# A change to a kernel

A Trainium2 kernel in Tile for eight cores. Each change is traced through the code before it is run; then its result is given, and at the end why.

## The inputs

From the reference program:

~~~python
kernel_name = 'mk_conv_preact_d2_conv_nchw384_ef7619'
~~~

The reference program's inputs, by name, type and shape, before any split over the cores:

~~~text
x: bfloat16 [8, 384, 32, 32]
L0_conv_ln_w: bfloat16 [384]
L0_conv_ln_b: bfloat16 [384]
L0_conv_in_proj_w: bfloat16 [1536, 384]
L0_conv_conv_w: bfloat16 [768, 3]
L0_conv_conv_b: bfloat16 [768]
L0_conv_x_proj_w: bfloat16 [56, 768]
L0_conv_dt_proj_w: bfloat16 [768, 24]
L0_conv_dt_proj_b: bfloat16 [768]
L0_conv_A_log: bfloat16 [768, 16]
L0_conv_D: bfloat16 [768]
L0_conv_out_proj_w: bfloat16 [384, 768]
L0_conv_mlp_w1: bfloat16 [1536, 384]
L0_conv_mlp_b1: bfloat16 [1536]
L0_conv_mlp_w2: bfloat16 [384, 1536]
L0_conv_mlp_b2: bfloat16 [384]
L1_conv_gate_w: bfloat16 [384, 4]
L1_conv_gate_b: bfloat16 [4]
L1_conv_w1: bfloat16 [4, 384, 384]
L1_conv_b1: bfloat16 [4, 384]
L1_conv_w2: bfloat16 [4, 384, 384]
L1_conv_b2: bfloat16 [4, 384]
~~~

## The kernel

This version passes the check below. Parts that the changes do not touch are left out, as marked.

~~~python
# ... lines 1 to 4 stand in the diff
F32 = mybir.dt.float32
BF = mybir.dt.bfloat16
AF = mybir.ActivationFunctionType
ALU = mybir.AluOpType
AX = mybir.AxisListType
ET = mybir.EngineType
P = 128
CT = 3
DB = 6
NS = 16
HT = 12
L = 1024
TC = 512
NB = TC // P
def input_shard_spec():
    return {"x": (("core_a", "core_b", "hbm"), None, None, None)}
def kernel(tc, ins, outs):
    nc = tc.nc
    out = outs[0]
    with ExitStack() as es:
        es.enter_context(nc.allow_low_precision(reason="bf16 operands"))
        es.enter_context(nc.allow_non_contiguous_dma(reason="small parameter loads"))
        K = Kern(tc, ins, out, es)
        with tc.manual_schedule(engines={ET.PE, ET.Activation, ET.DVE, ET.Pool, ET.SP}):
            K.run()
class Kern:
    def __init__(self, tc, ins, out, es):
        self.tc, self.nc, self.ins, self.out, self.es = tc, tc.nc, ins, out, es
        self.cp = es.enter_context(tc.tile_pool(name="cp", bufs=1))
        self.ps = es.enter_context(tc.tile_pool(name="ps", bufs=1, space=bass.MemoryType.PSUM))
        self.dram = es.enter_context(tc.tile_pool(name="dr", bufs=1, space=bass.MemoryType.DRAM))
    def c(self, shape, dt, name, tag=None, bufs=1):
        return self.cp.tile(shape, dt, name=name, tag=tag or name, bufs=bufs)
    def g(self, dt=F32, tag="g", shape=None):
        n = 512 if dt == F32 else 1024
        bufs = {"g": 3, "b": 3, "y": 2}[tag]
        t = self.ps.tile([P, n], dt, name="ps" + tag, tag=tag, bufs=bufs)
        return t
    def act(self, out, in_, func, bias=0.0, scale=1.0):
        return self.nc.scalar.activation(out, in_, func, bias=bias, scale=scale)
    def transpose_units(self, nat, nblk_in, ncols, dst, pin=P):
        nc = self.nc
        units = []
        for k in range(ncols // P):
            for j0 in range(0, nblk_in, 8):
                jn = min(8, nblk_in - j0)
                def unit(k=k, j0=j0, jn=jn):
                    ps = self.g(BF)
                    for j in range(jn):
                        nc.tensor.transpose(
                            ps[:, j * P:(j + 1) * P], nat[:, j0 + j, k * P:(k + 1) * P], self.ident[:]
                        )
                    self.act(dst[:, k, j0 * P:(j0 + jn) * P], ps[:, 0:jn * P], AF.Copy)
                units.append(unit)
        return units
# ... lines 60 to 86 stand in the diff
        for name, n in (
            ("L0_conv_ln_w", 3), ("L0_conv_ln_b", 3), ("L0_conv_conv_b", 6), ("L0_conv_dt_proj_b", 6),
            ("L0_conv_D", 6), ("L0_conv_mlp_b1", 12), ("L0_conv_mlp_b2", 3), ("L1_conv_b1", 12),
        ):
            src = ins[name]
            if len(src.shape) == 2:
# ... lines 93 to 120 stand in the diff
        self.ones = self.c([P, P], BF, "ones")
        nc.gpsimd.memset(self.ones[:], 1.0)
        self.ident = self.c([P, P], BF, "ident")
        nc.gpsimd.affine_select(
            self.ident[:], self.ones[:], pattern=[[1, P]], compare_op=ALU.is_equal, fill=0.0,
            base=0, channel_multiplier=-1,
# ... lines 127 to 133 stand in the diff
        def col(name):
# ... lines 135 to 146 stand in the diff
        nc.vector.tensor_copy(self.w_x[:, :, 0:24], pxv[:, :, 0:24])
# ... lines 148 to 160 stand in the diff
        nc.gpsimd.affine_select(
            self.dconv[:].rearrange("p j k q -> p (j k) q"),
            cwf[:].rearrange("p j k -> p (j k)").unsqueeze(2).to_broadcast([P, DB * 3, P]),
            pattern=[[0, DB * 3], [1, P]], compare_op=ALU.is_equal, fill=0.0, base=0, channel_multiplier=-1,
        )
        self.dskip = self.c([P, DB, P], BF, "dskip")
        rD = self.vec_at["L0_conv_D"]
        nc.gpsimd.affine_select(
# ... lines 169 to 177 stand in the diff
        for k in range(CT):
            nc.vector.bn_aggr(mv[:, k, :], stats[:, k, :, :])
# ... lines 180 to 195 stand in the diff
        nc.vector.tensor_scalar(var[:], var[:], 0.0, 1e-5, op0=ALU.max, op1=ALU.add)
        sc = self.c([P, CT], F32, nm + "sc")
        self.act(sc[:], var[:], AF.Ln)
        self.act(sc[:], sc[:], AF.Exp, scale=-0.5)
        sh = self.c([P, CT], F32, nm + "sh")
        nc.vector.scalar_tensor_tensor(
# ... lines 202 to 245 stand in the diff
                ps[:], lhsT=w[:, k, col0:col0 + P], rhs=self.xn[:, k, ch * TC:(ch + 1) * TC],
# ... lines 247 to 254 stand in the diff
                pss = []
                for j in range(j0, j0 + 3):
                    ps = self.g()
                    self.mm3(ps, self.w_in, (DB + j) * P, ch)
                    pss.append(ps)
                for j, ps in zip(range(j0, j0 + 3), pss):
                    zs = self.c([P, TC], BF, "zs", tag="zs", bufs=8)
                    self.act(zs[:], ps[:], AF.Silu)
# ... lines 263 to 272 stand in the diff
            def unit(j0=j0):
                for j in range(j0, j0 + 3):
                    ps = self.g()
                    self.mm3(ps, self.w_in, j * P, ch)
                    xm = self.c([P, TC + 2], BF, "xm", tag="xm", bufs=3)
                    nc.gpsimd.tensor_copy(xm[:, 0:2], self.xtail[:, j, :])
                    self.act(xm[:, 2:TC + 2], ps[:], AF.Copy)
                    nc.gpsimd.tensor_copy(self.xtail[:, j, :], xm[:, TC:TC + 2])
                    xms[j] = xm
            units.append(unit)
            def unit(j0=j0):
                pss = []
                for j in range(j0, j0 + 3):
                    ps = self.g()
                    for k in range(3):
                        nc.tensor.matmul(
                            ps[:], lhsT=self.dconv[:, j, k, :], rhs=xms[j][:, k:k + TC], start=(k == 0), stop=(k == 2)
                        )
                    pss.append(ps)
                for j, ps in zip(range(j0, j0 + 3), pss):
                    xc = self.c([P, TC], BF, "xc", tag="xc", bufs=9)
# ... lines 294 to 322 stand in the diff
                for j in range(j0, j0 + 3):
                    ps = self.g()
                    nc.tensor.matmul(
                        ps[:], lhsT=self.w_dt[:, j * P:(j + 1) * P], rhs=self.dbc[0:24, :], start=True, stop=True
                    )
                    pss.append(ps)
                us = []
                for j, ps in zip(range(j0, j0 + 3), pss):
# ... lines 331 to 338 stand in the diff
            def unit(j0=j0):
                for j, u in zip(range(j0, j0 + 3), self.us):
                    pt = self.g(BF)
                    for tb in range(NB):
                        nc.tensor.transpose(pt[:, tb * P:(tb + 1) * P], u[:, tb * P:(tb + 1) * P], self.ident[:])
                    uT = self.c([P, NB, P], BF, "uT", tag="uT", bufs=8)
# ... lines 345 to 352 stand in the diff
        n4 = slice(q * 4, q * 4 + 4)
        dg = self.c([P, NB, 4, P], BF, "dg", tag="dg", bufs=5)
        for tb in range(NB):
            nc.gpsimd.affine_select(
                dg[:, tb, :, :], self.bt[:, tb, n4].unsqueeze(2).to_broadcast([P, 4, P]),
                pattern=[[0, 4], [1, P]], compare_op=ALU.is_equal, fill=0.0, base=0, channel_multiplier=-1,
# ... lines 359 to 365 stand in the diff
        units = []
        self.w_out = self.c([P, DB, 384], BF, "w_out")
        units += self.transpose_units(self.nat_out, CT, 768, self.w_out)
        def stage(name, src, J, cols, tag, box):
            def load():
                nat = self.c([P, J, cols], BF, "nat", tag="nat", bufs=2)
                nc.sync.dma_start(out=nat[:], in_=src)
                box.append(nat)
            return load
        def later(name, src, J, cols, tag):
            box = []
            us = [stage(name, src, J, cols, tag, box)]
            def mk(i):
                def unit():
                    if len(box) == 1:
                        w = self.c([P, cols // P, J * P], BF, name, tag=tag)
                        setattr(self, name, w)
                        box.append(self.transpose_units(box[0], J, cols, w))
                    box[1][i]()
                return unit
            n = (cols // P) * ((J + 7) // 8)
            return us + [mk(i) for i in range(n)]
        units += later("w_m1", ins["L0_conv_mlp_w1"].rearrange("(j p) c -> p j c", p=P), HT, 384, "w_m1")
        units += later("w_m2", ins["L0_conv_mlp_w2"].rearrange("(j p) c -> p j c", p=P), CT, HT * P, "w_m2")
        self.moe_units = later(
# ... lines 391 to 405 stand in the diff
            self.act(t[:], self.dt[ch, db][:], AF.Exp, scale=self.A[:, db, n:n + 1])
# ... lines 407 to 424 stand in the diff
            for tb in range(NB):
                nc.tensor.matmul(
                    pb[:, tb * P:(tb + 1) * P], lhsT=self.uT[ch, db][:, tb, :], rhs=self.diag[ch, q][:, tb, i, :],
                    start=True, stop=True,
                )
            if n % 2 == 0:
                h2 = self.c([P, 2, TC], BF, "h2", tag="h2", bufs=4)
            init = 0.0 if ch == 0 else self.state[:, db, n:n + 1]
            nc.vector.tensor_tensor_scan(
# ... lines 434 to 460 stand in the diff
        if n == 1:
            yp = self.g(tag="y")
            yps[ch, db] = yp
            nc.tensor.matmul(yp[:], lhsT=self.dskip[:, db, :], rhs=self.xc[ch, db][:], start=True, stop=False)
        yp = yps[ch, db]
        for i in range(2):
            nc.tensor.matmul(yp[:], lhsT=self.ident[:], rhs=hc[:, i, :], start=False, stop=(n == NS - 1 and i == 1))
        if n == NS - 1:
            yg = self.c([P, TC], BF, "yg", tag="yg", bufs=6)
            nc.vector.tensor_tensor(yg[:], yp[:], self.zs[ch, db][:], op=ALU.mult)
            self.yg[ch, db] = yg
    def mlp_units(self, ch, tags=("g",)):
        nc = self.nc
        s = slice(ch * TC, (ch + 1) * TC)
        units = []
# ... lines 476 to 493 stand in the diff
                    box[h0 // 6] = self.c([P, 6, TC], BF, "hid", tag="nat", bufs=2)
                pss = []
                for h in range(h0, h0 + 3):
                    ps = self.g()
                    for k in range(CT):
                        nc.tensor.matmul(
                            ps[:], lhsT=self.w_m1[:, k, h * P:(h + 1) * P], rhs=box["t1"][:, k, :],
                            start=(k == 0), stop=(k == CT - 1),
                        )
                    pss.append(ps)
                for h, ps in zip(range(h0, h0 + 3), pss):
                    self.act(box[h // 6][:, h % 6, :], ps[:], AF.Gelu, bias=self.v["L0_conv_mlp_b1"](h))
            units.append(unit)
        for k in range(CT):
            def unit(k=k):
                ps = self.g()
                for h in range(HT):
                    nc.tensor.matmul(
                        ps[:], lhsT=self.w_m2[:, h, k * P:(k + 1) * P], rhs=box[h // 6][:, h % 6, :],
                        start=(h == 0), stop=(h == HT - 1),
                    )
                nc.vector.scalar_tensor_tensor(
                    self.xt[:, k, s], ps[:], self.v["L0_conv_mlp_b2"](k), self.xt[:, k, s], op0=ALU.add, op1=ALU.add
                )
                nc.vector.bn_stats(self.st2[:, k, ch, :], self.xt[:, k, s])
            units.append(unit)
        return units
    def tail(self):
        nc, tc = self.nc, self.tc
        for u in self.mlp_units(1):
            u()
        nc.scalar.preload_act_table_set("natural_log_exp_and_others")
        sc, sh = self.gn_affine(self.st2, "g2")
        xn = self.xn
        for k in range(CT):
            nc.vector.tensor_scalar(
                xn[:, k, :], self.xt[:, k, :], sc[:, k:k + 1], sh[:, k:k + 1], op0=ALU.mult, op1=ALU.add
            )
        NT = L // P
        pg = self.g()
        for tb in range(NT):
            for k in range(CT):
                nc.tensor.matmul(
                    pg[:, tb * 4:tb * 4 + 4], lhsT=xn[:, k, tb * P:(tb + 1) * P], rhs=self.gw[:, k, :],
                    start=(k == 0), stop=False,
                )
            nc.tensor.matmul(pg[:, tb * 4:tb * 4 + 4], lhsT=self.ones[0:1, :], rhs=self.gb[:], start=False, stop=True)
        t3 = lambda nm: self.c([P, NT, 4], F32, nm)
        t2 = lambda nm: self.c([P, NT], F32, nm)
        bc = lambda a: a[:].unsqueeze(2).to_broadcast([P, NT, 4])
        sco, m = t3("sco"), t2("gmx")
        pgv = pg[:, 0:NT * 4].rearrange("p (t e) -> p t e", e=4)
        nc.vector.reduce_max(m[:], pgv, axis=AX.X)
        nc.vector.tensor_tensor(sco[:], pgv, bc(m), op=ALU.subtract)
        self.act(sco[:], sco[:], AF.Exp)
# ... lines 549 to 551 left out
        nc.vector.tensor_tensor(sco[:], sco[:], bc(sm), op=ALU.mult)
# ... lines 553 to 558 left out
        for i in range(2):
            nc.vector.reduce_max(v[i][:], sco[:], axis=AX.X)
            nc.vector.tensor_tensor(key[:], sco[:], bc(v[i]), op=ALU.is_equal)
            nc.vector.tensor_tensor(key[:], key[:], rank[:], op=ALU.mult)
            nc.vector.reduce_max(km[:], key[:], axis=AX.X)
            nc.vector.tensor_tensor(oh[:, :, i, :], key[:], bc(km), op=ALU.is_equal)
            if i == 0:
                nc.vector.scalar_tensor_tensor(
                    sco[:], oh[:, :, 0, :], -4.0, sco[:], op0=ALU.mult, op1=ALU.add
                )
        w1 = t2("w1")
        nc.vector.tensor_tensor(w1[:], v[1][:], v[0][:], op=ALU.subtract)
        self.act(w1[:], w1[:], AF.Exp)
        nc.vector.tensor_scalar(w1[:], w1[:], 1.0, None, op0=ALU.add)
# ... lines 573 to 582 left out
        with tc.collective(replica_groups=[list(range(8))], shared_outs=[allf[:]], sems=1) as cc:
# ... lines 584 to 592 left out
        pd = self.c([P, 4], F32, "pd")
        nc.vector.tensor_tensor(pd[:], pf[:, 0:4], p1[:], op=ALU.subtract)
        cT = self.c([P, NT, 4], BF, "cT")
        tmp = t3("ctmp")
        nc.vector.tensor_tensor(tmp[:], bc(w1), pd[:].unsqueeze(1).to_broadcast([P, NT, 4]), op=ALU.mult)
        nc.vector.tensor_tensor(cT[:], tmp[:], p1[:].unsqueeze(1).to_broadcast([P, NT, 4]), op=ALU.add)
        ce = self.c([4, L], BF, "ce", tag="dA", bufs=7)
        w1bc = self.c([P, L], BF, "w1bc", tag="dA", bufs=7)
        for h in range(2):
            pc = self.g()
            pw = self.g()
            for i in range(4):
                tb = h * 4 + i
                nc.tensor.matmul(pc[0:4, i * P:(i + 1) * P], lhsT=cT[:, tb, :], rhs=self.ident[:], start=True, stop=True)
                nc.tensor.matmul(
                    pw[:, i * P:(i + 1) * P], lhsT=w1b[:, tb:tb + 1].to_broadcast([P, P]), rhs=self.ident[:],
# ... lines 609 to 613 left out
        for e in range(4):
            t = self.c([P, L], BF, "cbc%d" % e, tag="cb", bufs=5)
            nc.vector.tensor_scalar(t[:], w1bc[:], pd[:, e:e + 1], p1[:, e:e + 1], op0=ALU.mult, op1=ALU.add)
            cbc.append(t)
        res = self.xt
        for h in range(2):
            s = slice(h * 512, (h + 1) * 512)
            hd = []
            for e in range(4):
                t = self.c([P, CT, 512], BF, "hd", tag="dg", bufs=5)
                hd.append(t)
                for d in range(CT):
                    ps = self.g()
                    for k in range(CT):
                        nc.tensor.matmul(
                            ps[:], lhsT=self.w_e1[:, k, (e * CT + d) * P:(e * CT + d + 1) * P], rhs=xn[:, k, s],
                            start=(k == 0), stop=(k == CT - 1),
                        )
                    self.act(t[:, d, :], ps[:], AF.Relu, bias=self.v["L1_conv_b1"](e * CT + d))
                    nc.vector.tensor_tensor(t[:, d, :], t[:, d, :], cbc[e][:, s], op=ALU.mult)
            for k in range(CT):
                ps = self.g(tag="b")
                nc.tensor.matmul(ps[:], lhsT=self.b2[:, k * P:(k + 1) * P], rhs=ce[:, s], start=True, stop=False)
# ... lines 637 to 643 left out
        for h in range(2):
            for k in range(CT):
                every = self.c([P, 8, 512], BF, "every", tag="nat", bufs=2)
                with tc.collective(replica_groups=[list(range(8))], shared_outs=[every[:]], sems=1) as cc:
# ... lines 648 to 657 left out
~~~

## The check

Each version is built for the chip and then run in the instruction-level simulator with its race detector on. The run must end, and the outputs must be finite and agree with the reference within bounds. A version can fail by a data race, a semaphore race, a deadlock, NaN or inf, wrong values, a read of memory that it has not written, or a refusal by the build. The simulator fills memory that was never written with NaN and refuses most reads of bytes that still belong to an earlier tile. Tile gives a tile its slot at its first write; tiles of one tag take their slots in the order in which the code first writes them, while other ready work may be reordered; a deadlock over slots is found when the kernel is built.

## Change 1, to the kernel above

~~~diff
--- before.py
+++ after.py
@@ -1,4 +1,5 @@
 from contextlib import ExitStack
+import ml_dtypes
 import numpy as np
 import concourse.bass as bass
 from concourse import mybir
@@ -60,27 +61,24 @@
     def run(self):
         self.load()
         self.params()
-        self.groupnorm_layernorm()
-        for u in self.prologue_units(0, z=False):
-            u()
-        z0 = self.z_units(0)
-        side0 = z0 + self.late_units() + self.prologue_units(1, z=True)
-        self.scan_all(side0)
+        sc, sh = self.groupnorm1()
+        self.layernorm0(sc, sh)
+        self.first_chunk(sc, sh)
+        self.scan_all()
         self.tail()
     def load(self):
         nc, ins = self.nc, self.ins
         self.xt = self.c([P, CT, L], BF, "xt")
         xv = ins["x"][0].rearrange("(k p) h w -> p k (h w)", p=P)
         for k in range(CT):
-            nc.sync.dma_start(out=self.xt[:, k, :], in_=xv[:, k, :])
+            (nc.sync, nc.scalar, nc.sync)[k].dma_start(out=self.xt[:, k, :], in_=xv[:, k, :])
+        grp = (np.arange(384)[:, None] // 12 == np.arange(384)[None, :] // 12)
+        gt = nc.inline_tensor(np.ascontiguousarray(grp.astype(ml_dtypes.bfloat16)), name="grpmat")
+        self.gmat = self.c([P, CT, 384], BF, "gmat")
+        nc.scalar.dma_start(out=self.gmat[:], in_=gt[:, :].rearrange("(k p) c -> p k c", p=P))
         self.nat_in = self.c([P, HT, 384], BF, "nat_in", tag="nat", bufs=2)
-        nc.scalar.dma_start(
-            out=self.nat_in[:], in_=ins["L0_conv_in_proj_w"].rearrange("(j p) c -> p j c", p=P)
-        )
-        grp = (np.arange(384)[:, None] // 12 == np.arange(384)[None, :] // 12) / 12.0
-        gt = nc.inline_tensor(np.ascontiguousarray(grp.astype(np.float32)), name="grpmat")
-        self.gmat = self.c([P, CT, 384], F32, "gmat")
-        nc.sync.dma_start(out=self.gmat[:], in_=gt[:, :].rearrange("(k p) c -> p k c", p=P))
+        wv = ins["L0_conv_in_proj_w"].rearrange("(j p) c -> p j c", p=P)
+        nc.sync.dma_start(out=self.nat_in[:, 0:6, :], in_=wv[:, 0:6, :])
         self.rows = self.c([64, P], BF, "rows")
         r = 0
         self.vec_at = {}
@@ -93,28 +91,29 @@
                 src = src.rearrange("e (k p) -> (e k) p", p=P)
             else:
                 src = src.rearrange("(k p) -> k p", p=P)
-            nc.sync.dma_start(out=self.rows[r:r + n, :], in_=src)
+            (nc.sync if r % 2 else nc.scalar).dma_start(out=self.rows[r:r + n, :], in_=src)
             self.vec_at[name] = r
             r += n
         self.nrows = r
         self.cw = self.c([P, DB, 3], BF, "cw")
-        nc.sync.dma_start(out=self.cw[:], in_=ins["L0_conv_conv_w"].rearrange("(j p) k -> p j k", p=P))
+        nc.gpsimd.dma_start(out=self.cw[:], in_=ins["L0_conv_conv_w"].rearrange("(j p) k -> p j k", p=P))
         self.nat_x = self.c([56, DB * P], BF, "nat_x")
-        nc.sync.dma_start(out=self.nat_x[:], in_=ins["L0_conv_x_proj_w"][:, :])
+        nc.gpsimd.dma_start(out=self.nat_x[:], in_=ins["L0_conv_x_proj_w"][:, :])
         self.nat_dt = self.c([P, DB, 24], BF, "nat_dt")
-        nc.sync.dma_start(out=self.nat_dt[:], in_=ins["L0_conv_dt_proj_w"].rearrange("(j p) r -> p j r", p=P))
+        nc.gpsimd.dma_start(out=self.nat_dt[:], in_=ins["L0_conv_dt_proj_w"].rearrange("(j p) r -> p j r", p=P))
         self.alog = self.c([P, DB, NS], BF, "alog")
-        nc.sync.dma_start(out=self.alog[:], in_=ins["L0_conv_A_log"].rearrange("(j p) n -> p j n", p=P))
+        nc.gpsimd.dma_start(out=self.alog[:], in_=ins["L0_conv_A_log"].rearrange("(j p) n -> p j n", p=P))
+        nc.sync.dma_start(out=self.nat_in[:, 6:12, :], in_=wv[:, 6:12, :])
         self.gw = self.c([P, CT, 4], BF, "gw")
+        self.gb = self.c([1, 4], BF, "gb")
+        self.b2 = self.c([4, 384], BF, "b2")
+        self.nat_out = self.c([P, CT, 768], BF, "nat_out", tag="nat", bufs=2)
+    def late_loads(self):
+        nc, ins = self.nc, self.ins
+        nc.sync.dma_start(out=self.nat_out[:], in_=ins["L0_conv_out_proj_w"].rearrange("(j p) d -> p j d", p=P))
         nc.sync.dma_start(out=self.gw[:], in_=ins["L1_conv_gate_w"].rearrange("(k p) e -> p k e", p=P))
-        self.gb = self.c([1, 4], BF, "gb")
         nc.sync.dma_start(out=self.gb[:], in_=ins["L1_conv_gate_b"].rearrange("(a e) -> a e", a=1))
-        self.b2 = self.c([4, 384], BF, "b2")
         nc.sync.dma_start(out=self.b2[:], in_=ins["L1_conv_b2"][:, :])
-        self.nat_out = self.c([P, CT, 768], BF, "nat_out", tag="nat", bufs=2)
-        nc.sync.dma_start(
-            out=self.nat_out[:], in_=ins["L0_conv_out_proj_w"].rearrange("(j p) d -> p j d", p=P)
-        )
     def params(self):
         nc = self.nc
         nc.scalar.preload_act_table_set("natural_log_exp_and_others")
@@ -127,7 +126,30 @@
         )
         self.inv_c = self.c([P, P], BF, "inv_c")
         nc.gpsimd.memset(self.inv_c[:], 1.0 / P)
-        pv = self.g(BF)
+        self.eps = self.c([P, 1], F32, "eps")
+        nc.gpsimd.memset(self.eps[:], 1e-5)
+        self.w_x = self.c([P, DB, 64], BF, "w_x")
+        nc.gpsimd.memset(self.w_x[:], 0.0)
+        self.xtail = self.c([P, DB, 2], BF, "xtail")
+        nc.gpsimd.memset(self.xtail[:], 0.0)
+        self.state = self.c([P, DB, NS], BF, "state")
+        self.st1 = self.c([P, CT, 2, 6], F32, "st1")
+        for k in range(CT):
+            for h in range(2):
+                nc.vector.bn_stats(self.st1[:, k, h, :], self.xt[:, k, h * 512:(h + 1) * 512])
+        self.w_in = self.c([P, CT, HT * P], BF, "w_in", tag="w_in")
+        for k in range(CT):
+            self.w_in_unit(k, 0)
+    def w_in_unit(self, k, half):
+        ps = self.g(BF, tag=("g", "b")[half])
+        for j in range(6):
+            self.nc.tensor.transpose(
+                ps[:, j * P:(j + 1) * P], self.nat_in[:, half * 6 + j, k * P:(k + 1) * P], self.ident[:]
+            )
+        self.act(self.w_in[:, k, half * 768:half * 768 + 768], ps[:, 0:768], AF.Copy)
+    def params2(self):
+        nc = self.nc
+        pv = self.g(BF, tag="y")
         nc.tensor.transpose(pv[:, 0:self.nrows], self.rows[0:self.nrows, :], self.ident[0:self.nrows, 0:self.nrows])
         self.vec = self.c([P, 64], F32, "vec")
         nc.vector.tensor_copy(self.vec[:, 0:self.nrows], pv[:, 0:self.nrows])
@@ -135,12 +157,7 @@
             r = self.vec_at[name]
             return lambda k: self.vec[:, r + k:r + k + 1]
         self.v = {n: col(n) for n in self.vec_at}
-        self.w_in = self.c([P, CT, HT * P], BF, "w_in", tag="w_in")
-        for u in self.transpose_units(self.nat_in, HT, 384, self.w_in):
-            u()
-        self.w_x = self.c([P, DB, 64], BF, "w_x")
-        nc.gpsimd.memset(self.w_x[:], 0.0)
-        px = self.g(BF)
+        px = self.g(BF, tag="y")
         for j in range(DB):
             nc.tensor.transpose(px[:, j * 56:(j + 1) * 56], self.nat_x[:, j * P:(j + 1) * P], self.ident[0:56, 0:56])
         pxv = px[:, 0:DB * 56].rearrange("p (j r) -> p j r", j=DB)
@@ -148,13 +165,13 @@
         nc.vector.tensor_copy(self.w_x[:, :, 48:64], pxv[:, :, 24:40])
         nc.vector.tensor_copy(self.w_x[:, :, 32:48], pxv[:, :, 40:56])
         self.w_dt = self.c([24, DB * P], BF, "w_dt")
-        pd = self.g(BF)
+        pd = self.g(BF, tag="y")
         for j in range(DB):
             nc.tensor.transpose(pd[0:24, j * P:(j + 1) * P], self.nat_dt[:, j, :], self.ident[:])
         nc.vector.tensor_copy(self.w_dt[:], pd[0:24, 0:DB * P])
         self.A = self.c([P, DB, NS], F32, "A")
         self.act(self.A[:], self.alog[:], AF.Exp)
-        nc.vector.tensor_scalar(self.A[:], self.A[:], -1.0, None, op0=ALU.mult)
+        nc.gpsimd.tensor_scalar(self.A[:], self.A[:], -1.0, None, op0=ALU.mult)
         self.dconv = self.c([P, DB, 3, P], BF, "dconv")
         cwf = self.c([P, DB, 3], F32, "cwf")
         nc.gpsimd.tensor_copy(cwf[:], self.cw[:])
@@ -169,9 +186,6 @@
             self.dskip[:], self.vec[:, rD:rD + DB].unsqueeze(2).to_broadcast([P, DB, P]),
             pattern=[[0, DB], [1, P]], compare_op=ALU.is_equal, fill=0.0, base=0, channel_multiplier=-1,
         )
-        self.xtail = self.c([P, DB, 2], BF, "xtail")
-        nc.vector.memset(self.xtail[:], 0.0)
-        self.state = self.c([P, DB, NS], BF, "state")
     def gn_affine(self, stats, nm):
         nc = self.nc
         mv = self.c([P, CT, 2], F32, nm + "mv")
@@ -180,16 +194,21 @@
         sq = self.c([P, CT, 1], F32, nm + "sq")
         nc.vector.tensor_tensor(sq[:], mv[:, :, 0:1], mv[:, :, 0:1], op=ALU.mult)
         nc.vector.tensor_tensor(mv[:, :, 1:2], mv[:, :, 1:2], sq[:], op=ALU.add)
-        pg = self.g()
+        mh = self.c([P, CT, 2, 2], BF, nm + "mh")
+        nc.vector.tensor_copy(mh[:, :, 0, :], mv[:])
+        nc.vector.tensor_tensor(mh[:, :, 1, :], mv[:], mh[:, :, 0, :], op=ALU.subtract)
+        pg = self.g(tag="y")
         for ko in range(CT):
-            ks = [k for k in range(CT) if abs(k - ko) <= 1]
-            for i, k in enumerate(ks):
+            ks = [(k, i) for k in range(CT) if abs(k - ko) <= 1 for i in range(2)]
+            for i, (k, part) in enumerate(ks):
                 nc.tensor.matmul(
-                    pg[:, ko * 2:ko * 2 + 2], lhsT=self.gmat[:, k, ko * P:(ko + 1) * P], rhs=mv[:, k, :],
+                    pg[:, ko * 2:ko * 2 + 2], lhsT=self.gmat[:, k, ko * P:(ko + 1) * P], rhs=mh[:, k, part, :],
                     start=(i == 0), stop=(i == len(ks) - 1),
                 )
         gm = self.c([P, CT, 2], F32, nm + "gm")
-        nc.vector.tensor_copy(gm[:], pg[:, 0:CT * 2].rearrange("p (k s) -> p k s", s=2))
+        nc.vector.tensor_scalar(
+            gm[:], pg[:, 0:CT * 2].rearrange("p (k s) -> p k s", s=2), 1.0 / 12.0, None, op0=ALU.mult
+        )
         nc.vector.tensor_tensor(sq[:], gm[:, :, 0:1], gm[:, :, 0:1], op=ALU.mult)
         var = self.c([P, CT], F32, nm + "var")
         nc.vector.tensor_tensor(var[:].unsqueeze(2), gm[:, :, 1:2], sq[:], op=ALU.subtract)
@@ -202,44 +221,128 @@
             sh[:].unsqueeze(2), gm[:, :, 0:1], -1.0, sc[:].unsqueeze(2), op0=ALU.mult, op1=ALU.mult
         )
         return sc, sh
-    def groupnorm_layernorm(self):
-        nc = self.nc
-        st = self.c([P, CT, 2, 6], F32, "st1")
-        for k in range(CT):
-            for h in range(2):
-                nc.vector.bn_stats(st[:, k, h, :], self.xt[:, k, h * 512:(h + 1) * 512])
-        sc, sh = self.gn_affine(st, "g1")
+    def groupnorm1(self):
+        r = self.gn_affine(self.st1, "g1")
         self.xn = self.c([P, CT, L], BF, "xn")
+        return r
+    def ln_norm(self, h, sc, sh):
+        s = slice(h * 512, (h + 1) * 512)
+        for k in range(CT):
+            self.nc.vector.tensor_scalar(
+                self.xn[:, k, s], self.xt[:, k, s], sc[:, k:k + 1], sh[:, k:k + 1], op0=ALU.mult, op1=ALU.add
+            )
+        pm = self.g(tag="y")
+        for k in range(CT):
+            self.nc.tensor.matmul(pm[:], lhsT=self.inv_c[:], rhs=self.xn[:, k, s], start=(k == 0), stop=(k == 2))
+        return pm
+    def ln_center(self, h, k, pm, sq, pool):
+        s = slice(h * 512, (h + 1) * 512)
+        d = self.c([P, 512], BF, "lnd", tag="yg", bufs=6)
+        self.nc.vector.scalar_tensor_tensor(
+            d[:], pm[:], -1.0 / 3.0, self.xn[:, k, s], op0=ALU.mult, op1=ALU.add
+        )
+        if pool:
+            self.nc.gpsimd.tensor_tensor(sq[:, k, :], d[:], d[:], op=ALU.mult)
+        else:
+            self.act(sq[:, k, :], d[:], AF.Square)
+        return d
+    def ln_rstd(self, sq):
+        pe = self.g(tag="y")
+        for k in range(CT):
+            self.nc.tensor.matmul(pe[:], lhsT=self.inv_c[:], rhs=sq[:, k, :], start=(k == 0), stop=(k == 2))
+        v = self.c([P, 512], F32, "lnv", tag="dA", bufs=7)
+        self.act(v[:], pe[:], AF.Ln, bias=self.eps[:], scale=1.0 / 3.0)
+        rs = self.c([P, 512], BF, "lnr", tag="yg", bufs=6)
+        self.act(rs[:], v[:], AF.Exp, scale=-0.5)
+        return rs
+    def ln_out(self, h, ds, rs):
+        s = slice(h * 512, (h + 1) * 512)
+        nc = self.nc
+        for k in range(CT):
+            nc.vector.tensor_tensor(ds[k][:], ds[k][:], rs[:], op=ALU.mult)
+        for k in range(CT):
+            nc.vector.tensor_scalar(
+                self.xn[:, k, s], ds[k][:], self.v["L0_conv_ln_w"](k), self.v["L0_conv_ln_b"](k),
+                op0=ALU.mult, op1=ALU.add,
+            )
+    def layernorm0(self, sc, sh):
         sq = self.c([P, CT, 512], BF, "xsq", tag="scr", bufs=1)
-        for h in range(2):
-            s = slice(h * 512, (h + 1) * 512)
-            for k in range(CT):
-                nc.vector.tensor_scalar(
-                    self.xn[:, k, s], self.xt[:, k, s], sc[:, k:k + 1], sh[:, k:k + 1], op0=ALU.mult, op1=ALU.add
+        pm = self.ln_norm(0, sc, sh)
+        ds = [self.ln_center(0, k, pm, sq, False) for k in range(CT)]
+        rs = self.ln_rstd(sq)
+        self.params2()
+        self.ln_out(0, ds, rs)
+    def first_chunk(self, sc, sh):
+        nc = self.nc
+        self.xc, self.dt, self.uT, self.diag, self.Cb, self.zs, self.cd, self.bt = ({} for _ in range(8))
+        xms, ds1 = [], []
+        sq1 = self.c([P, CT, 512], BF, "xsq", tag="scr", bufs=1)
+        for j in range(DB):
+            ps = self.g(tag=("g", "b")[j // 3])
+            self.mm3(ps, self.w_in, j * P, 0)
+            if j == 0:
+                pm1 = self.ln_norm(1, sc, sh)
+            if j % 2 == 0:
+                ds1.append(self.ln_center(1, j // 2, pm1, sq1, True))
+            xm = self.c([P, TC + 2], BF, "xm0", tag="xm", bufs=3) if j < 3 else self.c([P, TC + 2], BF, "xm0", tag="u", bufs=3)
+            nc.gpsimd.tensor_copy(xm[:, 0:2], self.xtail[:, j, :])
+            if j % 2:
+                nc.vector.tensor_copy(xm[:, 2:TC + 2], ps[:])
+            else:
+                self.act(xm[:, 2:TC + 2], ps[:], AF.Copy)
+            nc.gpsimd.tensor_copy(self.xtail[:, j, :], xm[:, TC:TC + 2])
+            xms.append(xm)
+        rs1 = self.ln_rstd(sq1)
+        for j in range(DB):
+            ps = self.g(tag=("g", "b")[j // 3])
+            for k in range(3):
+                nc.tensor.matmul(ps[:], lhsT=self.dconv[:, j, k, :], rhs=xms[j][:, k:k + TC], start=(k == 0), stop=(k == 2))
+            xc = self.c([P, TC], BF, "xc", tag="xc", bufs=9)
+            self.act(xc[:], ps[:], AF.Silu, bias=self.v["L0_conv_conv_b"](j))
+            self.xc[0, j] = xc
+        self.dbc_unit(0, evac=nc.vector.tensor_copy)
+        self.ln_out(1, ds1, rs1)
+        for j in range(DB):
+            ps = self.g(tag=("g", "b")[j // 3])
+            nc.tensor.matmul(ps[:], lhsT=self.w_dt[:, j * P:(j + 1) * P], rhs=self.dbc[0:24, :], start=True, stop=True)
+            dt = self.c([P, TC], BF, "dt", tag="dt", bufs=8)
+            self.act(dt[:], ps[:], AF.Softplus, bias=self.v["L0_conv_dt_proj_b"](j))
+            self.dt[0, j] = dt
+        for j in range(DB):
+            u = self.c([P, TC + 2], BF, "u", tag="u", bufs=3)
+            nc.vector.tensor_tensor(u[:, 0:TC], self.dt[0, j][:], self.xc[0, j][:], op=ALU.mult)
+            pt = self.g(BF, tag="y")
+            for tb in range(NB):
+                nc.tensor.transpose(pt[:, tb * P:(tb + 1) * P], u[:, tb * P:(tb + 1) * P], self.ident[:])
+            uT = self.c([P, NB, P], BF, "uT", tag="uT", bufs=8)
+            nc.vector.tensor_copy(uT[:], pt[:, 0:NB * P].rearrange("p (t d) -> p t d", t=NB))
+            self.uT[0, j] = uT
+            if j == 0:
+                for q in range(4):
+                    self.bc_group(0, q)
+    def dbc_unit(self, ch, evac):
+        nc = self.nc
+        ps = self.g(tag="y" if ch == 0 else "g")
+        for j in range(DB):
+            nc.tensor.matmul(
+                ps[0:48, :], lhsT=self.w_x[:, j, 0:48], rhs=self.xc[ch, j][:], start=(j == 0), stop=(j == DB - 1)
+            )
+        dbc = self.c([48, TC], BF, "dbc", tag="dbc", bufs=1)
+        evac(dbc[:], ps[0:48, :])
+        self.dbc = dbc
+        cd = self.dram.tile([NS, TC], BF, name="cd%d" % ch)
+        nc.sync.dma_start(out=cd[:, :], in_=dbc[32:48, :])
+        self.cd[ch] = cd
+        pb = self.g(tag="y" if ch == 0 else "g")
+        for tb in range(NB):
+            for j in range(DB):
+                nc.tensor.matmul(
+                    pb[:, tb * NS:(tb + 1) * NS], lhsT=self.xc[ch, j][:, tb * P:(tb + 1) * P],
+                    rhs=self.w_x[:, j, 48:64], start=(j == 0), stop=(j == DB - 1),
                 )
-                nc.gpsimd.tensor_tensor(sq[:, k, :], self.xn[:, k, s], self.xn[:, k, s], op=ALU.mult)
-            pm, pe = self.g(), self.g()
-            for k in range(CT):
-                nc.tensor.matmul(pm[:], lhsT=self.inv_c[:], rhs=self.xn[:, k, s], start=(k == 0), stop=(k == 2))
-            for k in range(CT):
-                nc.tensor.matmul(pe[:], lhsT=self.inv_c[:], rhs=sq[:, k, :], start=(k == 0), stop=(k == 2))
-            m = self.c([P, 512], F32, "lnm", tag="dA", bufs=7)
-            self.act(m[:], pm[:], AF.Copy, scale=1.0 / 3.0)
-            v = self.c([P, 512], F32, "lnv", tag="dA", bufs=7)
-            nc.vector.tensor_tensor(v[:], m[:], m[:], op=ALU.mult)
-            nc.vector.scalar_tensor_tensor(v[:], pe[:], 1.0 / 3.0, v[:], op0=ALU.mult, op1=ALU.subtract)
-            nc.vector.tensor_scalar(v[:], v[:], 0.0, 1e-5, op0=ALU.max, op1=ALU.add)
-            self.act(v[:], v[:], AF.Ln)
-            rs = self.c([P, 512], BF, "lnr", tag="yg", bufs=6)
-            self.act(rs[:], v[:], AF.Exp, scale=-0.5)
-            for k in range(CT):
-                d = self.c([P, 512], BF, "lnd", tag="yg", bufs=6)
-                nc.vector.tensor_tensor(d[:], self.xn[:, k, s], m[:], op=ALU.subtract)
-                nc.vector.tensor_tensor(d[:], d[:], rs[:], op=ALU.mult)
-                nc.vector.tensor_scalar(
-                    self.xn[:, k, s], d[:], self.v["L0_conv_ln_w"](k), self.v["L0_conv_ln_b"](k),
-                    op0=ALU.mult, op1=ALU.add,
-                )
+        bt = self.c([P, NB, NS], F32, "bt", tag="bt", bufs=1)
+        evac(bt[:], pb[:, 0:NB * NS].rearrange("p (t n) -> p t n", t=NB))
+        self.bt = bt
     def mm3(self, ps, w, col0, ch):
         for k in range(CT):
             self.nc.tensor.matmul(
@@ -247,8 +350,6 @@
                 start=(k == 0), stop=(k == CT - 1),
             )
     def z_units(self, ch):
-        if not hasattr(self, "zs"):
-            self.zs = {}
         units = []
         for j0 in (0, 3):
             def unit(j0=j0):
@@ -263,10 +364,8 @@
                     self.zs[ch, j] = zs
             units.append(unit)
         return units
-    def prologue_units(self, ch, z):
-        nc = self.nc
-        if not hasattr(self, "xc"):
-            self.xc, self.dt, self.uT, self.diag, self.Cb = {}, {}, {}, {}, {}
+    def prologue_units(self, ch):
+        nc = self.nc
         units = []
         xms = {}
         for j0 in (0, 3):
@@ -294,29 +393,7 @@
                     self.act(xc[:], ps[:], AF.Silu, bias=self.v["L0_conv_conv_b"](j))
                     self.xc[ch, j] = xc
             units.append(unit)
-        def unit():
-            ps = self.g()
-            for j in range(DB):
-                nc.tensor.matmul(
-                    ps[0:48, :], lhsT=self.w_x[:, j, 0:48], rhs=self.xc[ch, j][:], start=(j == 0), stop=(j == DB - 1)
-                )
-            dbc = self.c([48, TC], BF, "dbc", tag="dbc", bufs=1)
-            self.act(dbc[:], ps[0:48, :], AF.Copy)
-            self.dbc = dbc
-            cd = self.dram.tile([NS, TC], BF, name="cd%d" % ch)
-            nc.sync.dma_start(out=cd[:, :], in_=dbc[32:48, :])
-            self.cd = cd
-            pb = self.g()
-            for tb in range(NB):
-                for j in range(DB):
-                    nc.tensor.matmul(
-                        pb[:, tb * NS:(tb + 1) * NS], lhsT=self.xc[ch, j][:, tb * P:(tb + 1) * P],
-                        rhs=self.w_x[:, j, 48:64], start=(j == 0), stop=(j == DB - 1),
-                    )
-            bt = self.c([P, NB, NS], F32, "bt", tag="bt", bufs=1)
-            self.act(bt[:], pb[:, 0:NB * NS].rearrange("p (t n) -> p t n", t=NB), AF.Copy)
-            self.bt = bt
-        units.append(unit)
+        units.append(lambda: self.dbc_unit(ch, lambda o, i: self.act(o, i, AF.Copy)))
         for j0 in (0, 3):
             def unit(j0=j0):
                 pss = []
@@ -331,8 +408,8 @@
                     dt = self.c([P, TC], BF, "dt", tag="dt", bufs=8)
                     self.act(dt[:], ps[:], AF.Softplus, bias=self.v["L0_conv_dt_proj_b"](j))
                     self.dt[ch, j] = dt
-                    u = self.c([P, TC], BF, "u", tag="u", bufs=3)
-                    nc.gpsimd.tensor_tensor(u[:], dt[:], self.xc[ch, j][:], op=ALU.mult)
+                    u = self.c([P, TC + 2], BF, "u", tag="u", bufs=3)
+                    nc.gpsimd.tensor_tensor(u[:, 0:TC], dt[:], self.xc[ch, j][:], op=ALU.mult)
                     us.append(u)
                 self.us = us
             units.append(unit)
@@ -345,8 +422,6 @@
                     self.act(uT[:], pt[:, 0:NB * P].rearrange("p (t d) -> p t d", t=NB), AF.Copy)
                     self.uT[ch, j] = uT
             units.append(unit)
-            if j0 == 0 and z:
-                units += self.z_units(ch)
         return units
     def bc_group(self, ch, q):
         nc = self.nc
@@ -359,7 +434,7 @@
             )
         self.diag[ch, q] = dg
         cb = self.c([P, 4, TC], BF, "cb", tag="cb", bufs=5)
-        nc.sync.dma_start(out=cb[:], in_=self.cd[n4, :].partition_broadcast(P))
+        nc.sync.dma_start(out=cb[:], in_=self.cd[ch][n4, :].partition_broadcast(P))
         self.Cb[ch, q] = cb
     def late_units(self):
         nc, ins = self.nc, self.ins
@@ -391,15 +466,48 @@
             "w_e1", ins["L1_conv_w1"].rearrange("e (j p) c -> p (e j) c", p=P), HT, 384, "w_in"
         ) + later("w_e2", ins["L1_conv_w2"].rearrange("e (j p) c -> p (e j) c", p=P), HT, 384, "w_e2")
         return units
-    def scan_all(self, side0):
-        nc = self.nc
-        for q in range(4):
-            self.bc_group(0, q)
+    def plan(self):
+        at = {}
+        def put(s, u):
+            at.setdefault(s, []).append(u)
+        put(1, self.late_loads)
+        for k in range(CT):
+            put(2 + k, lambda k=k: self.w_in_unit_b(k))
+        z0, z1 = self.z_units(0), self.z_units(1)
+        put(6, z0[0]); put(9, z0[1])
+        pr = self.prologue_units(1)
+        for s, u in zip((12, 15, 40, 44, 48, 52, 56, 70, 76), pr):
+            put(s, u)
+        put(61, z1[0]); put(82, z1[1])
+        put(60, lambda: self.bc_group(1, 0))
+        put(84, lambda: self.bc_group(1, 1))
+        put(88, lambda: self.bc_group(1, 2))
+        put(92, lambda: self.bc_group(1, 3))
+        late = self.late_units()
+        def spread(units, a, b):
+            free = [s for s in range(a, b) if s not in at and s - 1 not in at]
+            assert len(free) >= len(units), (len(free), len(units))
+            for i, u in enumerate(units):
+                put(free[i * len(free) // len(units)], u)
+        spread(late, 17, 96)
+        mlp = self.mlp_units(0)
+        for s, u in zip((104, 107, 110, 114, 120, 126, 132, 140, 145, 150), mlp):
+            put(s, u)
+        spread(self.moe_units, 112, 186)
+        return at
+    def w_in_unit_b(self, k):
+        ps = self.g(BF)
+        for j in range(6):
+            self.nc.tensor.transpose(ps[:, j * P:(j + 1) * P], self.nat_in[:, 6 + j, k * P:(k + 1) * P], self.ident[:])
+        self.act(self.w_in[:, k, 768:1536], ps[:, 0:768], AF.Copy)
+    def scan_all(self):
+        nc = self.nc
         steps = [(ch, db, n) for ch in range(2) for db in range(DB) for n in range(NS)]
         LEAD = 5
         dA = {}
         yps = {}
         pend = []
+        copies = []
         def emit_exp(s):
             ch, db, n = steps[s]
             t = self.c([P, TC], F32, "dA", tag="dA", bufs=7)
@@ -407,18 +515,11 @@
             dA[s] = t
         for s in range(LEAD):
             emit_exp(s)
-        side = list(side0)
         h2 = None
         self.yg = {}
+        at = self.plan()
         for s, (ch, db, n) in enumerate(steps):
-            if s == 96:
-                while side:
-                    side.pop(0)()
-                side = self.mlp_units(0) + self.moe_units
             if s + LEAD < len(steps):
-                if s + LEAD == 96:
-                    while side:
-                        side.pop(0)()
                 emit_exp(s + LEAD)
             q, i = n // 4, n % 4
             pb = self.g(tag="b")
@@ -434,27 +535,22 @@
                 h2[:, n % 2, :], dA.pop(s)[:], pb[:], initial=init, op0=ALU.mult, op1=ALU.add
             )
             if n % 2 == 1:
-                if ch == 0:
-                    nc.gpsimd.tensor_copy(self.state[:, db, n - 1:n + 1], h2[:, :, TC - 1])
                 hc = self.c([P, 2, TC], BF, "hc", tag="hc", bufs=3)
                 nc.gpsimd.tensor_tensor(
                     hc[:], h2[:], self.Cb[ch, q][:, i - 1:i + 1, :], op=ALU.mult
                 )
                 pend.append((s, ch, db, n, hc))
+                if ch == 0:
+                    copies.append((s, db, n, h2))
+            while copies and copies[0][0] <= s - 4:
+                _, cdb, cn, hh = copies.pop(0)
+                self.act(self.state[:, cdb, cn - 1:cn + 1], hh[:, :, TC - 1], AF.Copy)
             while pend and (pend[0][0] <= s - 4):
                 self.sum_pair(pend.pop(0), yps)
-            if s % 2 == 1 and side and not 96 <= s < 104:
-                side.pop(0)()
-            if ch == 0 and db == DB - 1 and n % 4 == 3:
-                while side and self.needs_bc(side):
-                    side.pop(0)()
-                self.bc_group(1, q)
+            for u in at.get(s, ()):
+                u()
         for p in pend:
             self.sum_pair(p, yps)
-        while side:
-            side.pop(0)()
-    def needs_bc(self, side):
-        return True
     def sum_pair(self, item, yps):
         nc = self.nc
         s, ch, db, n, hc = item
@@ -476,18 +572,18 @@
         if not hasattr(self, "st2"):
             self.st2 = self.c([P, CT, 2, 6], F32, "st2")
         box = {}
-        def unit():
-            t1 = self.c([P, CT, TC], BF, "t1", tag="scr", bufs=1)
-            box["t1"] = t1
-            for k in range(CT):
+        for k in range(CT):
+            def unit(k=k):
+                if k == 0:
+                    box["t1"] = self.c([P, CT, TC], BF, "t1", tag="scr", bufs=1)
                 ps = self.g()
                 for db in range(DB):
                     nc.tensor.matmul(
                         ps[:], lhsT=self.w_out[:, db, k * P:(k + 1) * P], rhs=self.yg[ch, db][:],
                         start=(db == 0), stop=(db == DB - 1),
                     )
-                self.act(t1[:, k, :], ps[:], AF.Copy)
-        units.append(unit)
+                self.act(box["t1"][:, k, :], ps[:], AF.Copy)
+            units.append(unit)
         for h0 in range(0, HT, 3):
             def unit(h0=h0):
                 if h0 % 6 == 0:
~~~

### Trace

1. Hunks in order.
- Imports: `ml_dtypes` added.
- `run`/`load`: `layernorm0`, `first_chunk` and `scan_all()` replace the side list. DMAs move between queues, `gmat` becomes bf16 ones, `nat_in` loads in halves, and `nat_out`, `gw`, `gb`, `b2` load in `late_loads`.
- `params`/`params2`: `w_in` is transposed in halves; tags g, b, y; new `eps`; `state` and `xtail` moved.
- `gn_affine`: `mh` hi/lo bf16 split, 1/12 moved to the evacuation.
- Layernorm: new `ln_*` methods; tags yg, dA, scr, y.
- `first_chunk`, `dbc_unit`: chunk 0 written out; tags xm, u, xc, dt, uT, y.
- `prologue_units`, `bc_group`: `u` gets TC+2 columns, `cd` is kept per chunk.
- `plan`, `scan_all`: work units are pinned to scan steps; state copies are deferred to ScalarE.
- `mlp_units`: the t1 unit is split into three.

2. `gn_affine`: is the bf16 mean too coarse? `mh[:, :, 1, :]` holds the residual `mv - mh0`, and both parts accumulate into one group of at most 6 matmuls, `start=(i == 0)`. The one-valued matrix is exact in bf16 and the scale follows as `1.0 / 12.0`. The sum is sound. The three ko groups use disjoint columns in one bank and run one after another.

3. Is each new name written before use? `self.v` is set in `params2()`, called before `self.ln_out(0, ds, rs)`. `eps` gets a memset in `params`. `w_in` columns 0..767 are written by `w_in_unit(k, 0)`, and `first_chunk` reads only `j * P` for j<6. Columns 768.. are written at steps 2, 3, 4; `z0[0]` reads them at step 6. These close. GpSimd's new compute operands (`self.A`, `sq`, `d` among them) are all SBUF, so its lack of PSUM access is respected.

4. Tag yg, 6 slots: three `lnd`, `lnr`, then three `lnd` for h=1. The seventh needs one of the first four released; their last readers are all in `ln_out(0)`, earlier in code. Tag u, 3 slots: `xm0` for j=3..5, read by the convolutions, then `u` afterwards. Both close by order.

5. Deferred state copies. h2 has 4 slots and a new tile every 2 steps. At an odd s the loop pops entries up to s-4, so s-5 is popped at s-1 and only s-3 and s-1 linger. At even s a new h2 finds a slot. State for chunk 0, db 5, is copied by step 99 and read from step 176 on. Closed by `copies[0][0] <= s - 4`.

6. Chunk-1 slots. The prologue units stand at 12, 15, 40, 44, 48, 52, 56, 70, 76. xc (9 slots): at 44 tiles 10–12 need xc[0,0..2], whose dskip reads are emitted by about step 37. dt (8): at 70 tiles 10–12 need dt[0,1..3], whose exps end by step 58. dg and cb (5): `bc_group(1,1)` at 84 needs group 0, last used at step 83. All fit.

7. `spread(late, 17, 96)`: range 79, 25 steps blocked, 54 free. Late units: 6 for `w_out`, 1+6 for `w_m1`, 1+12 for `w_m2`, 26 in all, so the assert holds. Tag nat (bufs=2) so far: nat_in (last read step 4), nat_out, then the m1 and m2 stages, all read before step 96. At 96 both slots come free.

8. Does nat still suffice after step 96? Users within the scan are the `w_e1` stage, hid0, hid1 and the `w_e2` stage. The old list was `self.mlp_units(0) + self.moe_units`, so the MLP finished before `w_e1` was staged. Now they interleave. The ten MLP units stand at 104, 107, 110 (t1), 114, 120, 126, 132 (h0 = 0, 3, 6, 9), 140, 145, 150 (w_m2).

9. Positions of `spread(self.moe_units, 112, 186)`. Each MLP step from 114 on and its successor are barred: 74-14 = 60 free. The list is 112, 113, 116–119, 122–125, 128–131, 134–139, 142–144, 147–149, 152–185. Units: 7 + 7 = 14, index i*60//14 = 0, 4, 8, 12, 17, 21, 25, 30, ... The `w_e1` stage falls at 112; its six transposes at 118, 124, 130, 137, 143, 149; the `w_e2` stage at 156.

10. Run nat through it. Step 112: the `w_e1` nat takes a slot and holds it until the transposes of step 149. Step 114: hid0 takes the other and is read by every w_m2 matmul (`rhs=box[h // 6][:, h % 6, :]`, h<6), last at 150. Step 126: `box[1]` is a third live tile of a two-slot tag. Its first write is the Gelu of that unit, `self.act(box[h // 6][:, h % 6, :], ps[:], AF.Gelu, ...)`.

11. Can reordering free a slot? Freeing hid0 needs the w_m2 units, which read hid1 itself. Freeing the `w_e1` nat needs the transposes of 130, 137, 143, 149. Each transpose unit opens `ps = self.g(BF)`, tag g with 3 slots. The unit at 126 has taken three g tiles, `for h in range(h0, h0 + 3)`, and each is released only by its Gelu into hid1. Tiles of one tag are first written in code order, so the transpose at 130 cannot pass them. The Gelu waits for nat, nat for the transpose, the transpose for g, g for the Gelu. The ring is closed whatever else is reordered.

12. Could an omitted line change the tag? The hid line is printed: `tag="nat", bufs=2`; the stage line likewise. The guard `if h0 % 6 == 0:` allocates at h0 = 0 and 6, as counted.

13. Forecast: everything up to the scan's second half appears sound. The fixed placement puts two live nat tiles in front of hid1 at step 126, and that cycle is certain on every schedule. It should surface as a slot deadlock when the kernel is built, before any value is compared.

Verdict before the run: it deadlocks (chance of passing: 4 in 100).

### Result

The version deadlocked.

~~~text
concourse.bass_interp.DeadlockException: Deadlock detected!
Tile hid_2504 (needed by I-2517, InstActivation from kernel.py::45) is waiting for a slot of tag 'nat' of pool 'cp' (bufs=2); all of that tag's slots are held by hid_2326, nat_2303.
Tile psg_2562 (needed by I-2563, InstMatmult from kernel.py::55) is waiting for a slot of tag 'g' of pool 'ps' (bufs=3); all of that tag's slots are held by psg_2505, psg_2509, psg_2513.
If the tiles on a line above must be live at the same time, raise bufs= for their tag or give some of them another tag.
Core 0, ins I-2518, InstActivation from kernel.py::45 deadlocked waiting for instruction I-2517, InstActivation from kernel.py::45 to start in instruction I-2518
Core 0, ins I-2519, InstActivation from kernel.py::45 deadlocked waiting for instruction I-2518, InstActivation from kernel.py::45 to start in instruction I-2519
Core 0, ins I-2564, InstMatmult from kernel.py::55 deadlocked waiting for instruction I-2563, InstMatmult from kernel.py::55 to start in instruction I-2564
Core 0, ins I-2565, InstMatmult from kernel.py::55 deadlocked waiting for instruction I-2564, InstMatmult from kernel.py::55 to start in instruction I-2565
Core 0, ins I-2566, InstMatmult from kernel.py::55 deadlocked waiting for instruction I-2565, InstMatmult from
~~~

## Trying a fix

Steps 10 and 11 found it: hid_2504 is hid1, held off by hid_2326 (hid0) and nat_2303 (the `w_e1` stage); psg_2562 is the transpose behind the three g tiles. The repair must stage `w_e1` after step 150's last hid reads, without another buffer.

~~~diff
--- before.py
+++ after.py
@@ -494,5 +494,5 @@
         for s, u in zip((104, 107, 110, 114, 120, 126, 132, 140, 145, 150), mlp):
             put(s, u)
-        spread(self.moe_units, 112, 186)
+        spread(self.moe_units, 151, 186)
         return at
     def w_in_unit_b(self, k):
~~~

Step 151 is barred because 150 is occupied, so 34 free steps, 152 to 185, carry 14 units. The `w_e1` stage falls at 152 and its last transpose at 166; the `w_e2` stage falls at 169 and its last transpose at 183. Both hid tiles are finished before, and both nat slots are free for the tail. No space is added. The remaining risk is a race or wrong values that the deadlock hid. Chance of passing: 80 in 100.

The patched version passed the check.

The pass confirms that the slot cycle is gone and that the check finds no second fault behind it; the patched version was not run on a chip. The patch cures the fault. It gives up the interleaving of the `w_e1` units with the chunk-0 MLP. "must stage `w_e1` after step 150's last hid reads" is too strong: by the code, finishing its transposes before step 126 would also free a `nat` slot. No run tested that.

## Why change 1 failed

The deciding rule comes from the check's slot rule and the code: tag `nat` has `bufs=2`, and tiles of one tag are first written in code order, so a third live tile waits for a release that must not itself depend on that tile. Before the change, the list `self.mlp_units(0) + self.moe_units` ran every chunk-0 `hid` read before `w_e1` was staged.

On a chip. The build stops while the instructions are being ordered, so no program exists and nothing reaches a chip.

The trace in hindsight. Steps 8 to 11 decided it, and their account of the two `nat` slots and the `g` tiles holds. In step 5 the offsets s-5, s-3 and s-1 fit only if s is the even step of its next sentence. Recounted: 60 free steps, indices 0, 4, 8, 12, 17, 21, 25, 30, and the transposes at 118 to 149 all hold, as do the 54 free steps and 26 late units of step 7. No deciding step rested on a left-out line. The doubts closed in steps 2 to 6 concern code that the patched version keeps, so its pass settles them for the check, for this schedule. The trace named no second fault, and the run showed none.

To carry over. When work units that share a slot tag are moved from a sequential list to an interleaved schedule, count the tiles of that tag live at each placement, and, where they exceed its slots, check whether every release that would make room needs the waiting tile itself or work held behind it, for example through another tag that is already full.
